# A change to a kernel

A Trainium2 kernel in Tile for eight cores. Each change is traced through the code before it is run; then its result is given, and at the end why.

## The inputs

From the reference program:

~~~python
kernel_name = 'mk_flamingo_gated_d1_seqx_r4_0c01fd'
~~~

The reference program's inputs, by name, type and shape, before any split over the cores:

~~~text
x: bfloat16 [16, 128, 256]
ctx_1024: bfloat16 [16, 128, 256]
g_xattn: bfloat16 [1]
g_ffn: bfloat16 [1]
L0_xattn_igate_w: bfloat16 [8, 768]
L0_xattn_igate_b: bfloat16 [8]
L0_xattn_fgate_w: bfloat16 [8, 768]
L0_xattn_fgate_b: bfloat16 [8]
L0_xattn_norm_w: bfloat16 [256]
L0_ffn_rw1: bfloat16 [256, 1024]
L0_ffn_rb1: bfloat16 [1024]
L0_ffn_rw2: bfloat16 [1024, 8]
L0_ffn_rb2: bfloat16 [8]
L0_ffn_ew1: bfloat16 [8, 256, 1024]
L0_ffn_eb1: bfloat16 [8, 1024]
L0_ffn_ew2: bfloat16 [8, 1024, 256]
L0_ffn_eb2: bfloat16 [8, 256]
~~~

## The kernel

This version passes the check below.

~~~python
import contextlib
import concourse.bass as bass
from concourse import mybir
from concourse.kernels.custom_comms.operand import get_peer_info
from concourse.libnrt import PhysicalAddress, logical_to_physical_core_id
F32 = mybir.dt.float32
BF16 = mybir.dt.bfloat16
F16 = mybir.dt.float16
I32 = mybir.dt.int32
U32 = mybir.dt.uint32
ALU = mybir.AluOpType
ACTF = mybir.ActivationFunctionType
AX = mybir.AxisListType
ENG = mybir.EngineType
CORES = ("core_a", "core_b", "hbm")
P = 128
NS = 512
ST = 128
NST = NS // ST
CAP = 1024.0
G = 40
def input_shard_spec():
    return {
        "x": (CORES, None, None),
        "ctx_1024": (CORES, None, None),
    }
def core(arm, logical):
    return PhysicalAddress.from_phys(logical_to_physical_core_id(logical, arm.node_id_4), node_id=arm.node_id_4)
def kernel(tc, ins, outs):
    nc = tc.nc
    out = outs[0]
    pid = nc.vector.partition_id()
    with (
        tc.sbuf_pool(name="const", bufs=1) as cp,
        tc.sbuf_pool(name="work", bufs=1) as wp,
        tc.sbuf_pool(name="hbuf", bufs=3) as hp,
        tc.psum_pool(name="psA", bufs=4) as pA,
        contextlib.ExitStack() as stack,
        tc.manual_schedule(engines={ENG.PE, ENG.Activation, ENG.DVE, ENG.Pool}),
    ):
        def bank(shape, dt=F32, name="pa"):
            return pA.tile(shape, dt, tag="a", name=name)
        xs = wp.tile([P, 2, 256], BF16, name="xs")
        cs = wp.tile([P, 2, 256], BF16, name="cs")
        nc.sync.dma_start(out=xs[:], in_=ins["x"].rearrange("b s c -> s b c"))
        nc.scalar.dma_start(out=cs[:], in_=ins["ctx_1024"].rearrange("b s c -> s b c"))
        gw = wp.tile([8, 2, 768], BF16, name="gw")
        nc.sync.dma_start(out=gw[:, 0, :], in_=ins["L0_xattn_igate_w"][:, :])
        nc.scalar.dma_start(out=gw[:, 1, :], in_=ins["L0_xattn_fgate_w"][:, :])
        brow = wp.tile([1, 160], BF16, name="brow")
        nc.vector.memset(brow[:], 0.0)
        wz = cp.tile([P, 512], BF16, name="wz")
        nc.vector.memset(wz[:], 0.0)
        ones = cp.tile([P, 256], BF16, name="ones")
        nc.vector.memset(ones[:], 1.0)
        nc.sync.dma_start(out=brow[0:1, 32:40], in_=ins["L0_xattn_igate_b"][:].unsqueeze(0))
        nc.scalar.dma_start(out=brow[0:1, 96:104], in_=ins["L0_xattn_fgate_b"][:].unsqueeze(0))
        nc.scalar.preload_act_table_set("natural_log_exp_and_others")
        eps = cp.tile([P, 1], F32, name="eps")
        nc.vector.memset(eps[:], 1e-5)
        one1 = cp.tile([P, 1], F32, name="one1")
        nc.vector.memset(one1[:], 1.0)
        epb = cp.tile([P, 1], F32, name="epb")
        nc.vector.memset(epb[:], 1e-6 * 1e-5 ** 0.5)
        onesf = cp.tile([P, P], F32, name="onesf")
        nc.vector.memset(onesf[:], 1.0)
        wT = wp.tile([P, 6, 160], BF16, name="wT")
        nc.vector.memset(wT[:], 0.0)
        ahl = wp.tile([P, P], BF16, name="ahl")
        nc.vector.memset(ahl[:], 0.0)
        mhl = wp.tile([P, P], BF16, name="mhl")
        nc.vector.memset(mhl[:], 0.0)
        rw1 = wp.tile([P, 2, 1024], BF16, name="rw1")
        nwg = wp.tile([P, 258], BF16, name="nwg")
        brows = wp.tile([P, P], BF16, name="brows")
        nc.vector.memset(brows[64:P, :], 0.0)
        rb2 = wp.tile([1, 8], BF16, name="rb2")
        rw2 = wp.tile([P, 8, 8], BF16, name="rw2")
        eb2 = wp.tile([8, 256], BF16, name="eb2")
        w1 = [wp.tile([P, 2, 1024], BF16, name=f"w1_{e}") for e in range(8)]
        w2 = [wp.tile([P, 8, 256], BF16, name=f"w2_{e}") for e in range(8)]
        def load_w(e):
            nc.sync.dma_start(out=w1[e][:], in_=ins["L0_ffn_ew1"][e].rearrange("(k p) h -> p k h", p=P))
            nc.sync.dma_start(out=w2[e][:], in_=ins["L0_ffn_ew2"][e].rearrange("(k p) c -> p k c", p=P))
        nc.sync.dma_start(out=rw1[:], in_=ins["L0_ffn_rw1"].rearrange("(k p) h -> p k h", p=P))
        nc.sync.dma_start(out=nwg[:, 256:257], in_=ins["g_xattn"][:].partition_broadcast(P))
        nc.sync.dma_start(out=nwg[:, 257:258], in_=ins["g_ffn"][:].partition_broadcast(P))
        nc.sync.dma_start(out=nwg[:, 0:256], in_=ins["L0_xattn_norm_w"][:].partition_broadcast(P))
        nc.sync.dma_start(out=brows[64:72, :], in_=ins["L0_ffn_rb1"][:].rearrange("(k p) -> k p", p=P))
        nc.sync.dma_start(out=brows[0:64, :], in_=ins["L0_ffn_eb1"].rearrange("e (k p) -> (e k) p", p=P))
        nc.sync.dma_start(out=rw2[:], in_=ins["L0_ffn_rw2"].rearrange("(k p) e -> p k e", p=P))
        load_w(0)
        nc.sync.dma_start(out=rb2[:], in_=ins["L0_ffn_rb2"][:].unsqueeze(0))
        nc.sync.dma_start(out=eb2[:], in_=ins["L0_ffn_eb2"][:, :])
        for e in range(1, 8):
            load_w(e)
        call = wp.tile([8, 8], BF16, name="call")
        every = [wp.tile([P, 8, 256], BF16, name=f"every{b}") for b in range(2)]
        cc = stack.enter_context(
            tc.collective(replica_groups=[list(range(8))], shared_outs=[call[:], every[0][:], every[1][:]], sems=3)
        )
        d0 = cp.tile([P, P], F32, name="d0")
        nc.gpsimd.iota(d0[:], [[1, P]], base=0, channel_multiplier=-1, allow_small_or_imprecise_dtypes=True)
        ident = cp.tile([P, P], BF16, name="ident")
        nc.vector.tensor_scalar(ident[:], d0[:], 0.0, None, ALU.is_equal)
        selv = cp.tile([P, 16], F32, name="selv")
        nc.gpsimd.iota(selv[:], [[-32, 2], [-1, 8]], base=0, channel_multiplier=1, allow_small_or_imprecise_dtypes=True)
        sel0 = cp.tile([P, 16], F32, name="sel0")
        nc.gpsimd.tensor_scalar(sel0[:], selv[:], 0.0, None, ALU.is_equal)
        sels = cp.tile([P, 16], F32, name="sels")
        nc.gpsimd.tensor_scalar(sels[:], selv[:], 64.0, None, ALU.is_equal)
        nc.gpsimd.tensor_tensor(sels[:], sels[:], sel0[:], ALU.add)
        sel = cp.tile([P, 16, P], BF16, name="sel")
        nc.gpsimd.tensor_copy(out=sel[:], in_=sels[:].unsqueeze(2).broadcast_to([P, 16, P]))
        sel5 = sel[:].rearrange("p (b c j) s -> p b c j s", b=2, c=2)
        vau = wp.tile([P, 2, 8, 33], BF16, name="vau")
        nc.gpsimd.memset(vau[:, :, :, 32:33], 1.0)
        vs = wp.tile([P, 2, 8], F32, name="vs")
        iota8 = cp.tile([P, 8], F32, name="iota8")
        nc.gpsimd.iota(iota8[:], [[1, 8]], base=0, channel_multiplier=0, allow_small_or_imprecise_dtypes=True)
        iota1 = cp.tile([P, 256], F16, name="iota1")
        nc.gpsimd.iota(iota1[:], [[1, 256]], base=1, channel_multiplier=0, allow_small_or_imprecise_dtypes=True)
        iotas = cp.tile([P, NS], F16, name="iotas")
        nc.gpsimd.iota(iotas[:], [[1, NS]], base=0, channel_multiplier=0, allow_small_or_imprecise_dtypes=True)
        tri = cp.tile([8, 8], F32, name="tri")
        nc.gpsimd.iota(tri[:], [[1, 8]], base=0, channel_multiplier=-1, allow_small_or_imprecise_dtypes=True)
        nc.gpsimd.tensor_scalar(tri[:], tri[:], 0.0, None, ALU.is_gt)
        trb = cp.tile([8, P], BF16, name="trb")
        slot = cp.tile([P, NST], F32, name="slot")
        nc.gpsimd.iota(slot[:], [[ST, NST]], base=0, channel_multiplier=1, allow_small_or_imprecise_dtypes=True)
        slot7 = cp.tile([P, 2], F32, name="slot7")
        nc.gpsimd.iota(slot7[:], [[P, 2]], base=0, channel_multiplier=1, allow_small_or_imprecise_dtypes=True)
        identf = cp.tile([P, P], F32, name="identf")
        nc.gpsimd.tensor_scalar(identf[:], d0[:], 0.0, None, ALU.is_equal)
        upper = cp.tile([P, P], BF16, name="upper")
        nc.gpsimd.tensor_scalar(upper[:], d0[:], 0.0, None, ALU.is_gt)
        mask = cp.tile([P, P], BF16, name="mask")
        st = {}
        def ln_stats(src, b, nm):
            if nm not in st:
                st[nm] = (
                    wp.tile([P, 2, 6], F32, name=f"st{nm}"),
                    wp.tile([P, 2, 2], F32, name=f"mv{nm}"),
                    wp.tile([P, 2], F32, name=f"rs{nm}"),
                )
            s_, mv, _ = st[nm]
            nc.vector.bn_stats(out=s_[:, b, :], in_=src[:, b, :])
            nc.vector.bn_aggr(out=mv[:, b, :], in_=s_[:, b, :])
        def ln_rstd(nm, bs=slice(0, 2)):
            _, mv, rs = st[nm]
            nc.scalar.activation(rs[:, bs], mv[:, bs, 1], ACTF.Ln, bias=eps[:])
            nc.scalar.activation(rs[:, bs], rs[:, bs], ACTF.Exp, scale=-0.5)
        def ln_apply(src, dst, b, nm, eng):
            _, mv, rs = st[nm]
            eng.tensor_scalar(dst[:, b, :], src[:, b, :], mv[:, b, 0:1], rs[:, b:b + 1], ALU.subtract, ALU.mult)
        with tc.psum_pool(name="psE", bufs=3) as pE, tc.psum_pool(name="psW", bufs=1) as pW:
            def small(shape, dt=F32, name="pe"):
                return pE.tile(shape, dt, tag="e", name=name)
            pwm = pW.tile([P, 512], F32, name="pwm")
            gates_ = []
            def warm(n, gate=None):
                for _ in range(n):
                    if gate is None:
                        nc.tensor.matmul(pwm[:], wz[:, 0:P], wz[:], start=True, stop=True)
                    else:
                        nc.tensor.matmul(pwm[0:1, :], gate[:], wz[:], start=True, stop=True)
            def gate():
                t = wp.tile([P, 1], BF16, name=f"gt{len(gates_)}")
                gates_.append(t)
                nc.vector.memset(t[:], 0.0)
                return t
            def tp(src, b, name):
                pt = small([P, 2, P], BF16, name=name)
                for c in range(2):
                    nc.tensor.transpose(pt[:, c, :], src[:, b, c * P:(c + 1) * P], ident[:])
                return pt
            cT = wp.tile([P, 2, 256], BF16, name="cT")
            qT = wp.tile([P, 2, 256], BF16, name="qT")
            q = wp.tile([P, 2, 256], BF16, name="q")
            xT = wp.tile([P, 2, 256], BF16, name="xT")
            warm(5)
            for b in range(2):
                ln_stats(xs, b, "1")
            ln_rstd("1")
            nc.vector.tensor_scalar(mask[:], d0[:], 0.0, -30000.0, ALU.is_lt, ALU.mult)
            for b in range(2):
                pt = tp(cs, b, "ptc")
                nc.vector.tensor_copy(out=cT[:, :, b * P:(b + 1) * P], in_=pt[:])
            pw = small([P, 6, 2, 8], BF16, name="pw")
            for j in range(6):
                for i in range(2):
                    nc.tensor.transpose(pw[:, j, i, :], gw[:, i, j * P:(j + 1) * P], ident[0:8, 0:8])
            nc.scalar.copy(wT[:, :, 32:160].rearrange("p j (g x) -> p j g x", x=64)[:, :, :, 0:8], pw[:])
            warm(3)
            pls = []
            def mask_mm():
                pl = bank([P, 2, 2, P], name="pl")
                nc.tensor.matmul(
                    pl[:].rearrange("p b c s -> p (b c) s"), ident[:],
                    mask[:].unsqueeze(1).broadcast_to([P, 4, P]), start=True, stop=False, skip_group_check=True,
                )
                pls.append(pl)
            mask_mm()
            for b in range(2):
                ln_apply(xs, q, b, "1", nc.vector)
            for b in range(2):
                pt = tp(q, b, "ptq")
                if b:
                    nc.scalar.copy(qT[:, :, b * P:(b + 1) * P], pt[:])
                else:
                    nc.vector.tensor_copy(out=qT[:, :, b * P:(b + 1) * P], in_=pt[:])
            for b in range(2):
                c3 = cs[:, b, :].rearrange("p (h d) -> p h d", d=32)
                nc.vector.tensor_reduce(vs[:, b, :], c3, AX.X, ALU.add)
            vw = wp.tile([P, 2, 8, 32], BF16, name="vw")
            nwt3 = nwg[:, 0:256].rearrange("p (h d) -> p h d", d=32)
            for b in range(2):
                c3 = cs[:, b, :].rearrange("p (h d) -> p h d", d=32)
                nc.vector.scalar_tensor_tensor(
                    vau[:, b, :, 0:32], vs[:, b, :].unsqueeze(2).broadcast_to([P, 8, 32]), -1.0 / 32, c3, ALU.mult, ALU.add
                )
                nc.gpsimd.tensor_tensor(vw[:, b], vau[:, b, :, 0:32], nwt3, ALU.mult)
            pg = small([P, P], name="pg")
            lst = [(brow[0:1, 32:160], ones[0:1, 0:P]), (brow[0:1, 0:P], ones[0:1, 0:P])]
            for j in (2, 3, 4, 5, 0, 1):
                for b in range(2):
                    lo = 32 - 32 * b
                    src = qT if j < 2 else cT
                    lst.append((wT[:, j, lo:lo + P], src[:, j % 2, b * P:(b + 1) * P]))
            for i, (l, r) in enumerate(lst):
                nc.tensor.matmul(pg[:], l, r, start=(i == 0), stop=(i == len(lst) - 1))
            fz = wp.tile([G, P], F32, name="fz")
            ab = wp.tile([G, P], F32, name="ab")
            ig = wp.tile([G, P], F32, name="ig")
            nc.scalar.activation(ab[:], pg[64:64 + G, :], ACTF.Abs)
            nc.scalar.activation(ab[:], ab[:], ACTF.Exp, scale=-1.0)
            nc.scalar.activation(ab[:], ab[:], ACTF.Ln, bias=one1[0:G, :])
            nc.vector.tensor_scalar(fz[:], pg[64:64 + G, :], 0.0, None, ALU.min)
            nc.vector.tensor_copy(out=ig[:], in_=pg[0:G, :])
            qk = []
            for j in range(4):
                pq = small([P, 2, 2, P], name="pq")
                for b in range(2):
                    for c in range(2):
                        nc.tensor.matmul(
                            pq[:, b, c, :],
                            cT[32 * j:32 * j + 32, c, b * P:(b + 1) * P],
                            qT[32 * j:32 * j + 32, c, b * P:(b + 1) * P],
                            start=True, stop=True,
                        )
                qs = wp.tile([P, 512], BF16, name=f"qk{j}")
                nc.scalar.activation(
                    qs[:], pq[:].rearrange("p b c s -> p (b c s)"), ACTF.Copy, scale=32.0 ** -0.5
                )
                qk.append(qs)
                if j < 3:
                    mask_mm()
            pb_ = small([P, 72], BF16, name="pbias")
            nc.tensor.transpose(pb_[:], brows[0:72, :], ident[0:72, 0:72])
            bcol = wp.tile([P, 72], F32, name="bcol")
            tg = wp.tile([P, 2], F32, name="tg")
            nc.scalar.activation(tg[:], nwg[:, 256:258], ACTF.Exp, scale=-2.0)
            lf = wp.tile([G, P], F32, name="lf")
            nc.vector.tensor_tensor(lf[:], fz[:], ab[:], ALU.subtract)
            F = wp.tile([G, P], F32, name="F")
            nc.vector.tensor_tensor_scan(F[:], onesf[0:G, :], lf[:], 0.0, ALU.mult, ALU.add)
            a = wp.tile([G, P], F32, name="a")
            nc.vector.tensor_tensor(a[:], ig[:], F[:], ALU.subtract)
            M = wp.tile([G, P], F32, name="M")
            nc.vector.tensor_tensor_scan(M[:], a[:], a[:], -3.0e38, ALU.max, ALU.max)
            nc.gpsimd.tensor_copy(out=ahl[0:G, :], in_=a[:])
            nc.gpsimd.tensor_tensor(ahl[64:64 + G, :], a[:], ahl[0:G, :], ALU.subtract)
            nc.vector.tensor_scalar(mhl[0:G, :], M[:], -1.0, None, ALU.mult)
            nc.vector.scalar_tensor_tensor(mhl[64:64 + G, :], M[:], -1.0, mhl[0:G, :], ALU.mult, ALU.subtract)
            mxd = wp.tile([G, P], F32, name="mxd")
            nc.vector.tensor_tensor(mxd[:], F[:], M[:], ALU.add)
            nc.vector.tensor_copy(out=bcol[:], in_=pb_[:])
            nc.gpsimd.tensor_scalar(tg[:], tg[:], 1.0, None, ALU.add)
            nc.vector.reciprocal(tg[:], tg[:])
            nc.gpsimd.tensor_scalar(tg[:], tg[:], 2.0, -1.0, ALU.mult, ALU.add)
            nc.vector.tensor_copy(out=trb[:], in_=tri[:, bass.ds(pid, 1)].broadcast_to([8, P]))
            for b in range(2):
                nc.gpsimd.memset(every[b][:], 0.0)
            eT7 = wp.tile([P, 2, 256], BF16, name="eT7")
            nc.gpsimd.memset(eT7[:], 0.0)
            eS = []
            for i in range(3):
                eS.append(wp.tile([P, 2, 256], BF16, name=f"eS{i}"))
                nc.gpsimd.memset(eS[i][:], 0.0)
            base = wp.tile([P, 9], F32, name="base")
            nc.gpsimd.memset(base[:, 0:1], 0.0)
            CT = []
            D = []
            for j in range(4):
                nc.tensor.matmul(pls[j][:], ahl[:], sel5[:, :, :, j, :], start=False, stop=False, skip_group_check=True)
                for b in range(2):
                    for c in range(2):
                        nc.tensor.matmul(
                            pls[j][:, b, c, :], sel5[:, b, c, j, :], mhl[:], start=False, stop=True, skip_group_check=True
                        )
                d = wp.tile([P, 512], BF16, name=f"D{j}")
                nc.scalar.activation(d[:], pls[j][:].rearrange("p b c s -> p (b c s)"), ACTF.Exp)
                D.append(d)
            for j in range(4):
                C = wp.tile([P, 2, 2, P], BF16, name=f"C{j}")
                nc.vector.tensor_tensor(C[:].rearrange("p b c s -> p (b c s)"), qk[j][:], D[j][:], ALU.mult)
                CT.append(C)
            pmx = small([P, G], name="pmx")
            nc.tensor.transpose(pmx[:], mxd[:], identf[0:G, 0:G])
            nx = wp.tile([P, 2, 8], F32, name="nx")
            for b in range(2):
                nc.scalar.activation(nx[:, b, :], pmx[:, 32 * b:32 * b + 8], ACTF.Exp, scale=-1.0)
            pcw = [bank([P, 8, 32], name="pcw") for b in range(2)]
            cv = [small([P, 8, 33], name="pc") for b in range(2)]
            for h in (0, 4, 1, 5, 2, 6, 3, 7):
                for b in range(2):
                    nc.tensor.matmul(cv[b][:, h, :], CT[h % 4][:, b, h // 4, :], vau[:, b, h, :], start=True, stop=True)
                    nc.tensor.matmul(pcw[b][:, h, :], CT[h % 4][:, b, h // 4, :], vw[:, b, h, :], start=True, stop=True)
            warm(7)
            nrm = wp.tile([P, 2, 8], F32, name="nrm")
            n2 = wp.tile([P, 2, 8], F32, name="n2")
            cw = wp.tile([P, 2, 8, 32], F32, name="cw")
            sq = wp.tile([P, 2, 8, 32], F32, name="sq")
            vr = wp.tile([P, 2, 8], F32, name="vr")
            x1 = wp.tile([P, 2, 256], F32, name="x1")
            xn = wp.tile([P, 2, 256], BF16, name="xn")
            def normalizer(b):
                nc.vector.scalar_tensor_tensor(nrm[:, b, :], cv[b][:, :, 32], -1.0, nx[:, b, :], ALU.mult, ALU.max)
                nc.vector.tensor_tensor(nrm[:, b, :], cv[b][:, :, 32], nrm[:, b, :], ALU.max)
            nc.scalar.activation(sq[:, 1], cv[1][:, :, 0:32], ACTF.Square)
            normalizer(0)
            nc.scalar.activation(sq[:, 0], cv[0][:, :, 0:32], ACTF.Square)
            normalizer(1)
            nc.scalar.activation(n2[:], nrm[:], ACTF.Square, bias=epb[:], scale=1e-5 ** 0.5)
            nc.scalar.activation(cw[:, 1], pcw[1][:], ACTF.Copy, scale=tg[:, 0:1])
            for b in (1, 0):
                nc.vector.tensor_reduce(vr[:, b, :], sq[:, b], AX.X, ALU.add)
            nc.vector.scalar_tensor_tensor(vr[:], vr[:], 1.0 / 32, n2[:], ALU.mult, ALU.add)
            nc.scalar.activation(vr[:], vr[:], ACTF.Ln)
            nc.scalar.activation(vr[:], vr[:], ACTF.Exp, scale=-0.5)
            warm(6, gate())
            nc.gpsimd.tensor_tensor(cw[:, 1], cw[:, 1], vr[:, 1, :].unsqueeze(2).broadcast_to([P, 8, 32]), ALU.mult)
            nc.gpsimd.tensor_tensor(x1[:, 1, :], cw[:, 1].rearrange("p h d -> p (h d)"), xs[:, 1, :], ALU.add)
            nc.vector.tensor_tensor(cw[:, 0], pcw[0][:], vr[:, 0, :].unsqueeze(2).broadcast_to([P, 8, 32]), ALU.mult)
            nc.vector.scalar_tensor_tensor(
                x1[:, 0, :], cw[:, 0].rearrange("p h d -> p (h d)"), tg[:, 0:1], xs[:, 0, :], ALU.mult, ALU.add
            )
            ln_stats(x1, 0, "2")
            ln_rstd("2", slice(0, 1))
            warm(4, gate())
            ln_stats(x1, 1, "2")
            ln_rstd("2", slice(1, 2))
            ln_apply(x1, xn, 0, "2", nc.vector)
            ln_apply(x1, xn, 1, "2", nc.vector)
            for b in range(2):
                pt = tp(xn, b, "ptx")
                if b:
                    nc.vector.tensor_copy(out=xT[:, :, b * P:(b + 1) * P], in_=pt[:])
                else:
                    nc.scalar.copy(xT[:, :, b * P:(b + 1) * P], pt[:])
            hr = wp.tile([P, 8, 256], BF16, name="hr")
            plg = [small([P, 8], name="plg") for b in range(2)]
            for b in range(2):
                nc.tensor.matmul(plg[b][:], ones[0:1, 0:P], rb2[:], start=True, stop=False)
            def logit(m):
                for b in range(2):
                    nc.tensor.matmul(plg[b][:], hr[:, m, b * P:(b + 1) * P], rw2[:, m, :], start=False, stop=(m == 7))
            for m in range(8):
                pr = bank([P, 256], name="pr")
                for k in range(2):
                    nc.tensor.matmul(pr[:], rw1[:, k, m * P:(m + 1) * P], xT[:, k, :], start=(k == 0), stop=(k == 1))
                if m % 2:
                    nc.vector.tensor_scalar(hr[:, m, :], pr[:], bcol[:, 64 + m:65 + m], 0.0, ALU.add, ALU.max)
                else:
                    nc.scalar.activation(hr[:, m, :], pr[:], ACTF.Relu, bias=bcol[:, 64 + m:65 + m])
                if m >= 4:
                    logit(m - 4)
            for m in range(4, 8):
                logit(m)
            warm(4)
            v8 = wp.tile([P, 2, 8], F32, name="v8")
            ix = wp.tile([P, 2, 8], U32, name="ix")
            for b in range(2):
                nc.vector.max(v8[:, b, :], plg[b][:])
            for b in range(2):
                nc.vector.max_index(ix[:, b, :], v8[:, b, :], plg[b][:])
            oh = wp.tile([P, 2, 2, 8], BF16, name="oh")
            nc.vector.tensor_tensor(
                oh[:],
                ix[:, :, 0:2].unsqueeze(3).broadcast_to([P, 2, 2, 8]),
                iota8[:].unsqueeze(1).unsqueeze(1).broadcast_to([P, 2, 2, 8]),
                ALU.is_equal,
            )
            mk = wp.tile([P, 2, 8], BF16, name="mk")
            nc.vector.tensor_tensor(mk[:], oh[:, :, 0, :], oh[:, :, 1, :], ALU.add)
            ppos = small([P, 3, 8], name="ppos")
            nc.tensor.matmul(ppos[:, 2, :], ones[:, 0:P], mk[:, 0, :], start=True, stop=False)
            nc.tensor.matmul(ppos[:, 2, :], ones[:, 0:P], mk[:, 1, :], start=False, stop=True)
            nc.tensor.matmul(ppos[:, 0, :], upper[:], mk[:, 0, :], start=True, stop=True)
            nc.tensor.matmul(ppos[:, 1, :], ones[:, 0:P], mk[:, 0, :], start=True, stop=False)
            nc.tensor.matmul(ppos[:, 1, :], upper[:], mk[:, 1, :], start=False, stop=True)
            meta = wp.tile([1, 8], I32, name="meta")
            nc.vector.tensor_scalar(meta[0:1, 0:8], ppos[0:1, 2, :], 1.0, None, ALU.max)
            posm = wp.tile([P, 2, 8], F32, name="posm")
            nc.vector.scalar_tensor_tensor(posm[:], ppos[:, 0:2, :], 1.0, mk[:], ALU.add, ALU.mult)
            cntm = wp.tile([1, 8], BF16, name="cntm")
            nc.vector.tensor_copy(out=cntm[:], in_=ppos[0:1, 2, :])
            nn = wp.tile([P, 8], F32, name="nn")
            nc.vector.tensor_copy(out=nn[:], in_=ppos[:, 2, :])
        inc_n = cc.remote_dma_broadcast_einops(call[:], cntm[:], remote_sem=cc.sems[2], repeat="R p f -> S (R p) f")
        with (
            tc.psum_pool(name="psX", bufs=2, reuse_waits="tile") as pX,
            tc.psum_pool(name="psO", bufs=1, reuse_waits="tile") as pO,
        ):
            poT = []
            for i in range(2):
                t = pO.tile([P, 2, 256], F32, name=f"po{i}")
                nc.tensor.matmul(t[:].rearrange("p c n -> p (c n)"), wz[:, 0:P], wz[:], start=True, stop=True)
                poT.append(t)
            def mkPe(e):
                Pe = hp.tile([P, 2, 256], BF16, name="Pe", tag="Pe")
                for b in range(2):
                    nc.vector.tensor_scalar(Pe[:, b, :], iota1[:], posm[:, b, e:e + 1], None, ALU.is_equal)
                return Pe
            Pes = {0: mkPe(0)}
            reason = "counts of 256 tokens per expert, made above"
            _, ns = nc.values_load_multi_w_load_instructions(
                meta[0:1, 0:8], engines=[ENG.PE, ENG.Activation, ENG.DVE], min_val=1, max_val=256,
                skip_runtime_bounds_check_because=reason,
            )
            rT = [nc.tensor.shape_register(e) for e in range(8)]
            rA = [nc.scalar.shape_register(e) for e in range(8)]
            rB = [nc.scalar.shape_register(8 + e) for e in range(8)]
            rV = [nc.vector.shape_register(e) for e in range(8)]
            rW = {e: nc.vector.shape_register(8 + e) for e in (2, 5)}
            for g4 in range(2):
                es = range(4 * g4, 4 * g4 + 4)
                nc.tensor.move_shape([rT[e] for e in es], [[(1, ns[e])] for e in es])
                nc.scalar.move_shape([rA[e] for e in es], [[(1, ns[e]), (256, 2)] for e in es])
                nc.scalar.move_shape([rB[e] for e in es], [[(1, ns[e])] for e in es])
                nc.vector.move_shape([rV[e] for e in es], [[(1, ns[e])] for e in es])
            eT = wp.tile([P, 2, NS + 256], BF16, name="eT")
            xes, hs = {}, {}
            def gather(e):
                px = pX.tile([P, 2, 256], F32, name="px", tag="x")
                for c in range(2):
                    for b in range(2):
                        nc.tensor.matmul(
                            px[:, c, :].shape_from_register(rT[e]),
                            xn[:, b, c * P:(c + 1) * P],
                            Pes[e][:, b, :].shape_from_register(rT[e]),
                            start=(b == 0), stop=(b == 1),
                        )
                xe = hp.tile([P, 2, 256], BF16, name="xe", tag="xe")
                nc.scalar.activation(xe[:].shape_from_register(rA[e]), px[:].shape_from_register(rA[e]), ACTF.Copy)
                xes[e] = xe
            def layer1(e):
                h = hp.tile([P, 8, 256], BF16, name="h", tag="h")
                hs[e] = h
                for m2 in range(4):
                    ph = bank([P, 2, 256], name="ph")
                    for mm in range(2):
                        m = 2 * m2 + mm
                        for k in range(2):
                            nc.tensor.matmul(
                                ph[:, mm, :].shape_from_register(rT[e]),
                                w1[e][:, k, m * P:(m + 1) * P],
                                xes[e][:, k, :].shape_from_register(rT[e]),
                                start=(k == 0), stop=(k == 1),
                            )
                    for mm in range(2):
                        m = 2 * m2 + mm
                        b_ = bcol[:, 8 * e + m:8 * e + m + 1]
                        if m2 % 2 == 0:
                            nc.vector.tensor_scalar(
                                h[:, m, :].shape_from_register(rV[e]), ph[:, mm, :].shape_from_register(rV[e]),
                                b_, 0.0, ALU.add, ALU.max,
                            )
                        else:
                            nc.scalar.activation(
                                h[:, m, :].shape_from_register(rB[e]), ph[:, mm, :].shape_from_register(rB[e]),
                                ACTF.Relu, bias=b_,
                            )
            def layer2(e):
                po = poT[e % 2]
                pos = [po[:, 0, :], po[:, 1, :]]
                if e >= 6:
                    pos[1] = bank([P, 256], name="po7")[:]
                if e == 6:
                    nc.tensor.matmul(pos[1], wz[:, 0:P], wz[:, 0:256], start=True, stop=True)
                for c in range(2):
                    for k in range(8):
                        nc.tensor.matmul(
                            pos[c].shape_from_register(rT[e]),
                            w2[e][:, k, c * P:(c + 1) * P],
                            hs[e][:, k, :].shape_from_register(rT[e]),
                            start=(k == 0), stop=(k == 7),
                        )
                if e == 7:
                    nc.scalar.activation(
                        eT7[:, 0, :].shape_from_register(rB[7]), pos[0].shape_from_register(rB[7]), ACTF.Copy
                    )
                    nc.vector.tensor_copy(
                        out=eT7[:, 1, :].shape_from_register(rV[7]), in_=pos[1].shape_from_register(rV[7])
                    )
                    return
                dst = eT[:, :, bass.ds(offs[e], 256)]
                if e == 6:
                    nc.scalar.copy(dst[:, 0, :], pos[0])
                    nc.vector.tensor_copy(out=dst[:, 1, :], in_=pos[1])
                    return
                t = eS[e % 3]
                if e in (2, 5):
                    nc.vector.tensor_copy(out=t[:].shape_from_register(rW[e]), in_=po[:].shape_from_register(rW[e]))
                else:
                    nc.scalar.activation(t[:].shape_from_register(rA[e]), po[:].shape_from_register(rA[e]), ACTF.Copy)
                pend.append((dst, t))
            pend = []
            def compact():
                for dst, t in pend:
                    nc.gpsimd.tensor_copy(out=dst, in_=t[:])
                pend.clear()
            inc = wp.tile([P, 8], F32, name="inc")
            off = wp.tile([P, 8], F32, name="off")
            g = wp.tile([P, 2, 8], F32, name="g")
            gp = wp.tile([P, 2, 2, 8], F32, name="gp")
            gj = wp.tile([P, 2, 2], F32, name="gj")
            offI = wp.tile([1, 8], I32, name="offI")
            offs = []
            pb = wp.tile([P, 2, 2], F32, name="pb")
            def offsets():
                nc.vector.tensor_tensor_scan(inc[:], onesf[:, 0:8], nn[:], 0.0, ALU.mult, ALU.add)
                nc.vector.tensor_tensor(pb[:, :, 1], v8[:, :, 1], v8[:, :, 0], ALU.subtract)
                nc.scalar.activation(pb[:, :, 1], pb[:, :, 1], ACTF.Exp)
                nc.vector.tensor_tensor(off[:], inc[:], nn[:], ALU.subtract)
                nc.vector.tensor_copy(out=offI[:], in_=off[0:1, :])
                nc.vector.scalar_tensor_tensor(
                    g[:], posm[:], -1.0, off[:].unsqueeze(1).broadcast_to([P, 2, 8]), ALU.add, ALU.add
                )
                nc.vector.memset(g[:, :, 7:8], 2.0 * NS)
                nc.vector.tensor_tensor(
                    ge[:], slot[:].unsqueeze(2).broadcast_to([P, NST, 8]), off[:].unsqueeze(1).broadcast_to([P, NST, 8]), ALU.is_ge
                )
                nc.vector.tensor_tensor(gp[:], oh[:], g[:].unsqueeze(2).broadcast_to([P, 2, 2, 8]), ALU.mult)
                nc.vector.tensor_scalar(pb[:, :, 0], pb[:, :, 1], 1.0, None, ALU.add)
                nc.vector.tensor_reduce(gj[:], gp[:], AX.X, ALU.add)
                nc.vector.reciprocal(pb[:, :, 0], pb[:, :, 0])
                nc.gpsimd.tensor_tensor(pb[:, :, 1], pb[:, :, 1], pb[:, :, 0], ALU.mult)
                nc.gpsimd.tensor_scalar(pb[:], pb[:], tg[:, 1:2], None, ALU.mult)
                nc.gpsimd.tensor_tensor(ohp[:], oh[:], pb[:].unsqueeze(3).broadcast_to([P, 2, 2, 8]), ALU.mult)
                nc.gpsimd.tensor_tensor(pd[:], ohp[:, :, 0, :], ohp[:, :, 1, :], ALU.add)
                nc.gpsimd.tensor_copy(out=pd7[:], in_=pd[:, :, 7])
            wd = wp.tile([P, 2, 8], BF16, name="wd")
            pd = wp.tile([P, 2, 8], F32, name="pd")
            pd7 = wp.tile([P, 2], BF16, name="pd7")
            ge = wp.tile([P, NST, 8], F32, name="ge")
            db = wp.tile([P, 8], F32, name="db")
            nb = wp.tile([P, NST], F32, name="nb")
            keep = wp.tile([P, NST], F32, name="keep")
            ohp = wp.tile([P, 2, 2, 8], F32, name="ohp")
            Gs = [[wp.tile([P, NS], BF16, name=f"G{b}{j}") for j in range(2)] for b in range(2)]
            def onehots(eng, b):
                for j in range(2):
                    eng.tensor_scalar(Gs[b][j][:], iotas[:], gj[:, b, j:j + 1], pb[:, b, j:j + 1], ALU.is_equal, ALU.mult)
            over = wp.tile([P, 2, 8], F32, name="over")
            def counts():
                pcn = pX.tile([P, 8], F32, tag="x", name="pcn")
                nc.tensor.matmul(pcn[:], trb[:], call[:], start=True, stop=True)
                nc.vector.scalar_tensor_tensor(
                    over[:], posm[:], -CAP, pcn[:].unsqueeze(1).broadcast_to([P, 2, 8]), ALU.add, ALU.add
                )
                nc.vector.tensor_tensor(base[:, 1:9], off[:], pcn[:], ALU.subtract)
                nc.vector.tensor_scalar(keep7[:], slot7[:], pcn[:, 7:8], CAP, ALU.add, ALU.is_lt)
            def weights():
                nc.gpsimd.tensor_tensor(db[:], base[:, 1:9], base[:, 0:8], ALU.subtract)
                nc.gpsimd.tensor_scalar(over[:], over[:], 0.5, None, ALU.is_lt)
                nc.gpsimd.tensor_tensor(wd[:], over[:], pd[:], ALU.mult)
                nc.gpsimd.tensor_tensor(ge[:], ge[:], db[:].unsqueeze(1).broadcast_to([P, NST, 8]), ALU.mult)
            def keeps():
                nc.vector.tensor_reduce(nb[:], ge[:], AX.X, ALU.add)
                nc.vector.scalar_tensor_tensor(keep[:], slot[:], -CAP, nb[:], ALU.add, ALU.is_lt)
            GT = wp.tile([ST, NST, 2, P], BF16, name="GT")
            wdT = wp.tile([8, 2, P], BF16, name="wdT")
            GT7 = wp.tile([P, 2, 2, P], BF16, name="GT7")
            keep7 = wp.tile([P, 2], F32, name="keep7")
            wsl7 = wp.tile([P, 2], F32, name="wsl7")
            def onehot_T7(ts):
                for t in ts:
                    pt = pX.tile([P, 2, P], BF16, tag="x", name="ppt7")
                    for b in range(2):
                        nc.tensor.transpose(pt[:, b, :], Pes[7][:, b, t * P:(t + 1) * P], ident[:])
                    if t:
                        nc.vector.tensor_copy(out=GT7[:, t], in_=pt[:])
                    else:
                        nc.scalar.copy(GT7[:, t], pt[:])
            def onehot_T(s):
                pt = pX.tile([ST, 2, P], F32, tag="x", name="ppt")
                for b in range(2):
                    for j in range(2):
                        nc.tensor.matmul(pt[:, b, :], Gs[b][j][:, s * ST:(s + 1) * ST], ident[:], start=(j == 0), stop=(j == 1))
                if s % 2:
                    nc.vector.tensor_copy(out=GT[:, s], in_=pt[:])
                else:
                    nc.scalar.copy(GT[:, s], pt[:])
            def slot_weights():
                pt = pX.tile([P, 2, P], BF16, tag="x", name="pwd")
                for b in range(2):
                    nc.tensor.transpose(pt[0:8, b, :], wd[:, b, :], ident[:])
                nc.vector.tensor_copy(out=wdT[:], in_=pt[0:8])
            def slot_weights7():
                ps = pX.tile([P, 8], F32, tag="x", name="pws")
                for t in range(2):
                    for b in range(2):
                        nc.tensor.matmul(
                            ps[:, t:t + 1], Pes[7][:, b, t * P:(t + 1) * P], pd7[:, b:b + 1],
                            start=(b == 0), stop=(b == 1),
                        )
                nc.vector.tensor_tensor(wsl7[:], ps[:, 0:2], keep7[:], ALU.mult)
            eo = wp.tile([ST, NST, 256], BF16, name="eo")
            y = wp.tile([P, 2, 256], BF16, name="y")
            eo7 = wp.tile([P, 2, 256], BF16, name="eo7")
            def scaled(dst, pt, w, dve):
                pf = pt if isinstance(pt, bass.AP) else pt[:]
                if dve:
                    nc.vector.tensor_scalar(dst, pf, w, None, ALU.mult)
                else:
                    nc.scalar.activation(dst, pf, ACTF.Copy, scale=w)
            def combine(s, bs=(0, 1)):
                for b in bs:
                    nc.tensor.matmul(py[b][:], GT[:, s, b, :], eo[:, s, :], start=False, stop=False)
            def turn(pt, src, s, n):
                for c in range(2):
                    if pt.dtype == F32:
                        nc.tensor.matmul(
                            pt[:, c * P:(c + 1) * P], src[:, c, s * n:(s + 1) * n], ident[:], start=True, stop=True
                        )
                    else:
                        nc.tensor.transpose(pt[:, c * P:(c + 1) * P], src[:, c, s * n:(s + 1) * n], ident[:])
            def split(s):
                if s == 3:
                    pet = poT[0][:, 0, :]
                else:
                    pet = bank([ST, 256], BF16, name="pet") if s == 2 else pX.tile([ST, 256], BF16, tag="x", name="pet")
                turn(pet, eT, s, ST)
                scaled(eo[:, s, :], pet, keep[0:ST, s:s + 1], s % 2 == 0)
            gather(0)
            Pes[1] = mkPe(1)
            for e in (6, 7):
                Pes[e] = wp.tile([P, 2, 256], BF16, name=f"Pe{e}")
                for b in range(2):
                    nc.gpsimd.tensor_scalar(Pes[e][:, b, :], iota1[:], posm[:, b, e:e + 1], None, ALU.is_equal)
            gather(1)
            Pes[2] = mkPe(2)
            layer1(0)
            nc.vector.move_shape([rW[e] for e in (2, 5)], [[(1, ns[e]), (256, 2)] for e in (2, 5)])
            offsets()
            reason = "the counts add up to 512"
            _, offs = nc.values_load_multi_w_load_instructions(
                offI[0:1, 0:6], engines=[ENG.Pool], min_val=0, max_val=NS, skip_runtime_bounds_check_because=reason
            )
            _, off6 = nc.values_load_multi_w_load_instructions(
                offI[0:1, 6:7], engines=[ENG.Activation, ENG.DVE], min_val=0, max_val=NS,
                skip_runtime_bounds_check_because=reason,
            )
            offs = list(offs) + list(off6)
            for e in range(8):
                if e + 2 < 8:
                    gather(e + 2)
                if e + 3 < 6:
                    Pes[e + 3] = mkPe(e + 3)
                if e + 1 < 8:
                    layer1(e + 1)
                if e == 1:
                    onehot_T7((0,))
                if e == 2:
                    cc.wait_inc(cc.sems[2], inc_n, acquire=[call[:]])
                    counts()
                    for b in range(2):
                        onehots(nc.vector, b)
                    weights()
                    onehot_T7((1,))
                if e == 4:
                    keeps()
                if e == 6:
                    slot_weights()
                for s in {3: (0,), 4: (1,), 5: (2,)}.get(e, ()):
                    onehot_T(s)
                if 3 <= e < 6:
                    nc.tensor.matmul(poT[e % 2][:].rearrange("p c n -> p (c n)"), wz[:, 0:P], wz[:], start=True, stop=True)
                layer2(e)
                compact()
                if e == 2:
                    slot_weights7()
                for s in {5: (3,)}.get(e, ()):
                    onehot_T(s)
            py = [bank([P, 256], name="py") for b in range(2)]
            for b in range(2):
                nc.tensor.matmul(py[b][:], wdT[:, b, :], eb2[:], start=True, stop=False)
            for s in range(NST):
                split(s)
            for t in range(2):
                pet = bank([P, 256], BF16, name="pet7") if t else pX.tile([P, 256], BF16, tag="x", name="pet7")
                turn(pet, eT7, t, P)
                scaled(eo7[:, t, :], pet, wsl7[:, t:t + 1], t == 0)
            for s in range(NST):
                combine(s)
            for b in range(2):
                for t in range(2):
                    nc.tensor.matmul(py[b][:], GT7[:, t, b, :], eo7[:, t, :], start=False, stop=(t == 1))
                nc.vector.tensor_tensor(y[:, b, :], py[b][:], x1[:, b, :], ALU.add)
        for arm in tc.SwitchCoreId([ENG.Pool], n=512):
            rank = arm.logical % 8
            to = core(arm, arm.logical - rank)
            for b in range(2):
                cc.remote_dma(
                    every[b][:, rank, :], y[:, b, :], remote_sem=cc.sems[b],
                    pid=to.pnc, routing_id=to.rid, dma_engine_mask=get_peer_info(arm.pa, to).peer_dma_mask,
                )
            if rank == 0:
                got = sum(get_peer_info(core(arm, arm.logical + r), to).peer_dma_mask.bit_count() for r in range(8))
                for b in range(2):
                    cc.wait_inc(cc.sems[b], got, acquire=[every[b][:]])
        for b in range(2):
            nc.sync.dma_start(out=out.rearrange("(r b) s c -> b s r c", b=2)[b], in_=every[b][:])
~~~

## The check

Each version is built for the chip and then run in the instruction-level simulator with its race detector on. The run must end, and the outputs must be finite and agree with the reference within bounds. A version can fail by a data race, a semaphore race, a deadlock, NaN or inf, wrong values, a read of memory that it has not written, or a refusal by the build. The simulator fills memory that was never written with NaN and refuses most reads of bytes that still belong to an earlier tile. Tile gives a tile its slot at its first write; tiles of one tag take their slots in the order in which the code first writes them, while other ready work may be reordered; a deadlock over slots is found when the kernel is built.

## Change 1, to the kernel above

~~~diff
--- before.py
+++ after.py
@@ -56,8 +56,8 @@
         nc.sync.dma_start(out=brow[0:1, 32:40], in_=ins["L0_xattn_igate_b"][:].unsqueeze(0))
         nc.scalar.dma_start(out=brow[0:1, 96:104], in_=ins["L0_xattn_fgate_b"][:].unsqueeze(0))
         nc.scalar.preload_act_table_set("natural_log_exp_and_others")
-        eps = cp.tile([P, 1], F32, name="eps")
-        nc.vector.memset(eps[:], 1e-5)
+        mh = cp.tile([P, 8], F32, name="mh")
+        nc.vector.memset(mh[:], -0.5)
         one1 = cp.tile([P, 1], F32, name="one1")
         nc.vector.memset(one1[:], 1.0)
         epb = cp.tile([P, 1], F32, name="epb")
@@ -148,8 +148,8 @@
             nc.vector.bn_aggr(out=mv[:, b, :], in_=s_[:, b, :])
         def ln_rstd(nm, bs=slice(0, 2)):
             _, mv, rs = st[nm]
-            nc.scalar.activation(rs[:, bs], mv[:, bs, 1], ACTF.Ln, bias=eps[:])
-            nc.scalar.activation(rs[:, bs], rs[:, bs], ACTF.Exp, scale=-0.5)
+            nc.vector.tensor_scalar(rs[:, bs], mv[:, bs, 1], 1e-5, None, ALU.add)
+            nc.gpsimd.tensor_tensor(rs[:, bs], rs[:, bs], mh[:, 0:bs.stop - bs.start], ALU.pow)
         def ln_apply(src, dst, b, nm, eng):
             _, mv, rs = st[nm]
             eng.tensor_scalar(dst[:, b, :], src[:, b, :], mv[:, b, 0:1], rs[:, b:b + 1], ALU.subtract, ALU.mult)
@@ -279,16 +279,6 @@
             nc.vector.reciprocal(tg[:], tg[:])
             nc.gpsimd.tensor_scalar(tg[:], tg[:], 2.0, -1.0, ALU.mult, ALU.add)
             nc.vector.tensor_copy(out=trb[:], in_=tri[:, bass.ds(pid, 1)].broadcast_to([8, P]))
-            for b in range(2):
-                nc.gpsimd.memset(every[b][:], 0.0)
-            eT7 = wp.tile([P, 2, 256], BF16, name="eT7")
-            nc.gpsimd.memset(eT7[:], 0.0)
-            eS = []
-            for i in range(3):
-                eS.append(wp.tile([P, 2, 256], BF16, name=f"eS{i}"))
-                nc.gpsimd.memset(eS[i][:], 0.0)
-            base = wp.tile([P, 9], F32, name="base")
-            nc.gpsimd.memset(base[:, 0:1], 0.0)
             CT = []
             D = []
             for j in range(4):
@@ -335,9 +325,10 @@
             nc.scalar.activation(cw[:, 1], pcw[1][:], ACTF.Copy, scale=tg[:, 0:1])
             for b in (1, 0):
                 nc.vector.tensor_reduce(vr[:, b, :], sq[:, b], AX.X, ALU.add)
-            nc.vector.scalar_tensor_tensor(vr[:], vr[:], 1.0 / 32, n2[:], ALU.mult, ALU.add)
-            nc.scalar.activation(vr[:], vr[:], ACTF.Ln)
-            nc.scalar.activation(vr[:], vr[:], ACTF.Exp, scale=-0.5)
+            for b in (1, 0):
+                nc.vector.scalar_tensor_tensor(vr[:, b, :], vr[:, b, :], 1.0 / 32, n2[:, b, :], ALU.mult, ALU.add)
+            for b in (1, 0):
+                nc.gpsimd.tensor_tensor(vr[:, b, :], vr[:, b, :], mh[:], ALU.pow)
             warm(6, gate())
             nc.gpsimd.tensor_tensor(cw[:, 1], cw[:, 1], vr[:, 1, :].unsqueeze(2).broadcast_to([P, 8, 32]), ALU.mult)
             nc.gpsimd.tensor_tensor(x1[:, 1, :], cw[:, 1].rearrange("p h d -> p (h d)"), xs[:, 1, :], ALU.add)
@@ -348,9 +339,9 @@
             ln_stats(x1, 0, "2")
             ln_rstd("2", slice(0, 1))
             warm(4, gate())
+            ln_apply(x1, xn, 0, "2", nc.vector)
             ln_stats(x1, 1, "2")
             ln_rstd("2", slice(1, 2))
-            ln_apply(x1, xn, 0, "2", nc.vector)
             ln_apply(x1, xn, 1, "2", nc.vector)
             for b in range(2):
                 pt = tp(xn, b, "ptx")
@@ -358,6 +349,16 @@
                     nc.vector.tensor_copy(out=xT[:, :, b * P:(b + 1) * P], in_=pt[:])
                 else:
                     nc.scalar.copy(xT[:, :, b * P:(b + 1) * P], pt[:])
+            for b in range(2):
+                nc.gpsimd.memset(every[b][:], 0.0)
+            eT7 = wp.tile([P, 2, 256], BF16, name="eT7")
+            nc.gpsimd.memset(eT7[:], 0.0)
+            eS = []
+            for i in range(3):
+                eS.append(wp.tile([P, 2, 256], BF16, name=f"eS{i}"))
+                nc.gpsimd.memset(eS[i][:], 0.0)
+            base = wp.tile([P, 9], F32, name="base")
+            nc.gpsimd.memset(base[:, 0:1], 0.0)
             hr = wp.tile([P, 8, 256], BF16, name="hr")
             plg = [small([P, 8], name="plg") for b in range(2)]
             for b in range(2):
@@ -658,11 +659,7 @@
             _, offs = nc.values_load_multi_w_load_instructions(
                 offI[0:1, 0:6], engines=[ENG.Pool], min_val=0, max_val=NS, skip_runtime_bounds_check_because=reason
             )
-            _, off6 = nc.values_load_multi_w_load_instructions(
-                offI[0:1, 6:7], engines=[ENG.Activation, ENG.DVE], min_val=0, max_val=NS,
-                skip_runtime_bounds_check_because=reason,
-            )
-            offs = list(offs) + list(off6)
+            offs = list(offs)
             for e in range(8):
                 if e + 2 < 8:
                     gather(e + 2)
@@ -681,6 +678,11 @@
                     onehot_T7((1,))
                 if e == 4:
                     keeps()
+                    _, off6 = nc.values_load_multi_w_load_instructions(
+                        offI[0:1, 6:7], engines=[ENG.Activation, ENG.DVE], min_val=0, max_val=NS,
+                        skip_runtime_bounds_check_because=reason,
+                    )
+                    offs.extend(off6)
                 if e == 6:
                     slot_weights()
                 for s in {3: (0,), 4: (1,), 5: (2,)}.get(e, ()):
@@ -702,9 +704,9 @@
                 pet = bank([P, 256], BF16, name="pet7") if t else pX.tile([P, 256], BF16, tag="x", name="pet7")
                 turn(pet, eT7, t, P)
                 scaled(eo7[:, t, :], pet, wsl7[:, t:t + 1], t == 0)
-            for s in range(NST):
-                combine(s)
-            for b in range(2):
+            for b in range(2):
+                for s in range(NST):
+                    combine(s, (b,))
                 for t in range(2):
                     nc.tensor.matmul(py[b][:], GT7[:, t, b, :], eo7[:, t, :], start=False, stop=(t == 1))
                 nc.vector.tensor_tensor(y[:, b, :], py[b][:], x1[:, b, :], ALU.add)
~~~

### Trace

1. The hunks, in order.
 - Constants: `eps` [P,1] goes, `mh` [P,8] F32 = -0.5 arrives (DVE memset).
 - `ln_rstd`: ACT Ln and Exp become a DVE add of 1e-5 and a Pool `pow` on `rs`.
 - Pool memsets of `every`, `eT7`, `eS`, `base` leave the gate section.
 - `vr`: one DVE op becomes two, and Ln/Exp become two Pool `pow` calls.
 - `ln_apply(x1, xn, 0, ...)` moves ahead of `ln_stats(x1, 1, "2")`.
 - The memsets reappear after the `xT` copies.
 - The `off6` register load moves from after `offsets()` into `e == 4`, and the list `offs` is extended there.
 - The final accumulation goes b-major over the banks of `py`.

2. Names. Is `eps` still read anywhere? Its only reader was `bias=eps[:]` in `ln_rstd`, now replaced; `epb` and `one1` keep their own memsets. `mh` is written by DVE near the top and first read by Pool in `ln_rstd("1")`, a cross-engine read after write on a tracked tile. A partition grows by 28 bytes before padding, too little for a space sum.

3. Shapes in `ln_rstd`. First call: `bs=slice(0,2)`, so `mv[:, bs, 1]` is [P,2] with step 2, `rs[:, bs]` is [P,2], `mh[:, 0:2]` is [P,2]. Later calls: slice(0,1) and slice(1,2), width 1, `mh[:, 0:1]`. All three agree. Every operand is F32 in SBUF, so the Pool instruction touches no PSUM.

4. Is `pow` legal in a Pool `tensor_tensor`? The Trainium skill does not say which ALU operations Pool's `tensor_tensor` takes, so this stays a residual risk of a build refusal. The arithmetic can be checked: exp(-0.5 ln(v+1e-5)) equals (v+1e-5)^-0.5, and variance is non-negative, so the base is at least about 1e-5 and no NaN arises. In-place use on `rs` is element by element, with input and output at the same address.

5. `vr`. ACT writes all of `n2` before DVE's two ops, which give mean square plus `n2` per b. `n2` is (nrm·sqrt(1e-5)+1e-6·sqrt(1e-5))², and `nrm` is at least `nx` = exp(...), so the base is positive. `vr[:, b, :]` and `mh[:]` are both [P,8]. Pool's next read is `vr[:, 1, :]` in the `cw` product: the same partitions on each Q7 core, so the skill's warning about one core reading another's partitions does not apply. DVE's read of `vr[:, 0, :]` waits on Pool.

6. Can DVE and Pool wait on each other? Pool's order here: pow vr1, pow vr0, multiply cw1, add x1[1], pow rs[0:1], pow rs[1:2], memsets. DVE's: vr ops, gate memset, cw0, x1[0], stats 0, add eps, gate memset, apply 0, stats 1, add eps, apply 1. Pow rs0 needs stats 0, which needs vr0 only. Apply 0 needs pow rs0; stats 1 needs Pool's x1[1], earlier in Pool's order. Pow rs1 needs DVE's second add, which precedes apply 1. Each wait points backwards, so there is no cycle. The apply for b=0 reads `rs[:, 0:1]`; the later write is to column 1.

7. Moved memsets, local uses. `eT7` is first used in `layer2(7)`, `eS[0]` in `layer2(0)`, `base[:, 1:9]` in `counts()`, `base[:, 0:8]` in `weights()`. All follow in program order, and tracked tiles make ACT or DVE wait for Pool's memset of `eT7` and `eS`, and order Pool's read in `weights()` after that of `base`. The Python names are bound before the closures run. `wp` gives these tiles no shared tag, so no slot is taken from another tile.

8. Moved memsets, the cross-core use. `every` on core 0 receives remote writes from all eight cores; a memset still running there would race them or erase them. A peer sends only after its own `y`, which follows `cc.wait_inc(cc.sems[2], inc_n, ...)`, which needs core 0's counts. Formerly the chain ran memset, then Pool's `x1[:, 1, :]`, then DVE, then `cntm`, then the broadcast. Now the memsets come after the last Pool work that `cntm` depends on, so that data chain is gone.

9. Does anything else order them? `inc_n = cc.remote_dma_broadcast_einops(...)` still follows the memsets in program order, just as it did before, and `every` is declared in `shared_outs`. The final sends and their wait sit under `tc.SwitchCoreId([ENG.Pool], n=512)`, so remote DMAs of this collective are issued from Pool there; if the broadcast is too, it stands behind the memsets in Pool's manual order. Issue order alone is not a completion claim, however, and the broadcast's engine and the collective's readiness protocol are not printed. On the peer's side much follows: the counts wait, `counts()`, `weights()`, six further experts, the combine, then the send. In time the memset of 4096 bf16 per partition ends long before; in provable order the printed lines leave a gap that the collective's code must close.

10. `off6`. After `offsets()`, `offs = list(offs)` holds indices 0 to 5. Trips e=0..3 use `offs[0]`..`offs[3]` in `layer2`. At e=4 the load runs before `layer2(4)` and the list grows to 7. At e=5 `offs[5]` is the Pool value; at e=6 `dst` uses `offs[6]` on ACT and DVE, the engines it was loaded for; e=7 returns before reading `offs`. `offI` has a single write, so the late load sees the same value, and `compact()` takes only Pool offsets, since e=6 never appends to `pend`.

11. Combine. `py[0]` and `py[1]` are separate tiles, hence separate banks. Each opens with the `wdT` matmul, start=True. Then b=0 runs s=0..3, t=0, t=1 with stop=True, and DVE adds; b=1 does the same. While DVE reads `py[0]`, PE writes the other bank, so the `first_mm` clearing rule and the collision rule are both respected. All `eo` and `eo7` writes precede the loop. The tag "a" order (py, py, pet, pet7) is untouched.

12. Weighing. Arithmetic, shapes, offsets, banks and waits all hold. The riskiest new access is the late Pool memset of `every`, covered by program order ahead of the broadcast whose increment every peer awaits. Next is Pool `pow`, whose legality is unstated. No failure follows from the printed lines; the forecast is a pass, with a data race on `every` as the first alternative.

Verdict before the run: it passes the check (chance of passing: 69 in 100).

### Result

The version failed with a data race.

~~~text
concourse.bass_interp.WorkerRaceCondition: Worker process crashed during simulation: 1 (exit code 1)
Worker 1 raised bass_rust.RaceCondition: Multi-core race on every0_189: prior op issued by core 0, current op issued by core 3 (detected on core 0)
WRITE(every0_189) without proper synchronization with prior op WRITE(every0_189) which is core 0 Pool instruction #35, but this WRITE is only synchronized with core 0 Pool instructions through #34.
Prior Instruction I-524 :  PL Memset wait:S[DMAHOSTGEN0_88]>=16 out=[dt.bfloat16@every0_189_set:[[2048, 128], [1, 2048]]] mode=Const constant=0  update:S[Pool_88]++1 layer=timed_kernel
Current Instruction I-1331 :  PL RemoteDMAHostgenTriggerAnt wait:S[monotonic_255]>=R[Pool_monotonic_255_cnt] out=[dt.bfloat16@every0_189_set+768:[[2048, 128], [1, 256]]] in=[dt.bfloat16@y_711_set:[[512, 128], [1, 256]]] local_sem_update=SyncUpdate(sync_type='semaphore', id=122, ant_name='DMAHOSTGEN2_88', update_mode='sem-add-imm', update_value=16, update_reg=None) dma_engine_masks=[65535] alu_ops=[0] n_srcs=[1] n_dsts=[1] dst_core_ids=[4] dst_routing_ids=[0] dst_write_sems=[101] dst_write_sem_names=['collective_0_88'] src_core_ids=[256] src_read_sems=[256] src_read_sem_names=['']  layer=timed_ [cut]
Prior Instruction Traceback:
File "kernel.py", line 353, in kernel
nc.gpsimd.memset(every[b][:], 0.0)
Current Instruction Traceback:
File "kernel.py", line 717, in kernel
cc.remote_dma(
~~~

## Trying a fix

Step 8 found it: `every0_189` is `every[0]`, Memset I-524 is core 0's Pool #35, and core 3's I-1331, ordered only through #34, is the send. `every[1]` has the same slip. Both memsets must precede Pool work that `cntm` awaits; their former place does that.

~~~diff
--- before.py
+++ after.py
@@ -280,4 +280,6 @@
             nc.gpsimd.tensor_scalar(tg[:], tg[:], 2.0, -1.0, ALU.mult, ALU.add)
             nc.vector.tensor_copy(out=trb[:], in_=tri[:, bass.ds(pid, 1)].broadcast_to([8, P]))
+            for b in range(2):
+                nc.gpsimd.memset(every[b][:], 0.0)
             CT = []
             D = []
@@ -350,6 +352,4 @@
                 else:
                     nc.scalar.copy(xT[:, :, b * P:(b + 1) * P], pt[:])
-            for b in range(2):
-                nc.gpsimd.memset(every[b][:], 0.0)
             eT7 = wp.tile([P, 2, 256], BF16, name="eT7")
             nc.gpsimd.memset(eT7[:], 0.0)
~~~

Both `every` memsets now precede the Pool `pow` calls and the `x1[:, 1, :]` add. DVE waits for those before `cntm`, and every peer's send follows the broadcast of `cntm`, so the order is complete for both buffers. The memsets of `eT7`, `eS` and `base` stay late, since only local code uses them. No tile or space is added. The remaining risk is a value mismatch from `pow`, or a later fault that the race hid. Chance of passing: 92 in 100.

The patched version passed the check.

The run confirms that the earlier place of the two memsets closes the race. It was not run on a chip, and no run tested `every[1]` alone. The patch cures the fault; it gives up the late place of these two memsets, while the others stay moved. "Both `every` memsets now precede the Pool `pow` calls" is too wide: the `pow` of `ln_rstd("1")` comes before them.

## Why change 1 failed

The deciding rule comes from the message: a peer's write into a buffer needs a chain of dependencies from the last local write of it, and "only synchronized with core 0 Pool instructions through #34" shows where that chain ended. Before the change, Pool's later `cw` and `x1` work, on which `cntm` depends, carried the memsets into the chain; `counts()` then carried it on to each peer's `y`.

On a chip only the checker objects: the peer's send comes after six further experts and the combine (not run).

The trace in hindsight. Step 8 found the fault: "so that data chain is gone". Step 9 then looked for a substitute in the place of `cc.remote_dma_broadcast_einops` after the memsets, and step 12 closed on it: "covered by program order ahead of the broadcast". That goes against step 9's own sentence that issue order is not a completion claim.

The printed code gave no such cover. The broadcast reads `cntm`, which DVE writes, and neither its source nor its destination is `every`, so it has no data dependence on the memset. The Trainium skill's "GPSIMD Engine Reference" adds that completion gates what waits on the instruction's semaphore and does not hold back the next Pool instruction. Step 8 should have set the forecast.

"Just as it did before" in step 9 passed over what the old place had gained from Pool's later `x1` work. Step 4's `pow` doubt did not stop the build, and the patched version keeps `pow`.

To carry over. When a local memset of a buffer that peers write is moved, check that the message releasing those peers still depends, by a wait or by data, on the memset itself or on compute work that follows it on its engine; standing ahead of the broadcast in program order is not enough for the detector.
